# A change to a kernel

A Trainium2 kernel in raw Bass for eight cores. Each change is traced through the code before it is run; then its result is given, and at the end why.

## The inputs

From the reference program:

~~~python
kernel_name = 'mk_macaron_d1_jaxref_1024_c2f859'
def setup_inputs(seed: int = 0):
    np.random.seed(seed)
    _w = jnp.asarray
    def _L0_attn_setup():
        import jax, jax.numpy as jnp
        import numpy as np
        D_MODEL = 1024
        key = jax.random.key(seed)
        kx, kq, kk, kv = jax.random.split(key, 4)
        B, T, D = (4, 2048, D_MODEL)
        bound = np.sqrt(6.0 / D) / np.sqrt(3.0)
        x = jax.random.normal(kx, (B, T, D), dtype=jnp.float32)
        w_q = jax.random.uniform(kq, (D, D), jnp.float32, -bound, bound)
        w_k = jax.random.uniform(kk, (D, D), jnp.float32, -bound, bound)
        w_v = jax.random.uniform(kv, (D, D), jnp.float32, -bound, bound)
        return {'x': x, 'w_q': w_q, 'w_k': w_k, 'w_v': w_v}
    _L0_attn_in = _L0_attn_setup()
    def _L0_ffn_setup():
        import jax, jax.numpy as jnp
        import numpy as np
        EPS = 1e-05
        def _quantize(W):
            gamma = jnp.mean(jnp.abs(W))
            return jnp.clip(jnp.round(W / (gamma + EPS)), -1.0, 1.0)
        key = jax.random.key(seed)
        k_x, k_w1, k_b1, k_w2, k_b2 = jax.random.split(key, 5)
        n_embd = 1024
        d_ff = 4 * n_embd
        B, S = (4, 4096)
        bound1 = 1.0 / np.sqrt(n_embd)
        bound2 = 1.0 / np.sqrt(d_ff)
        x = jax.random.normal(k_x, (B, S, n_embd), dtype=jnp.float32)
        W1 = jax.random.uniform(k_w1, (d_ff, n_embd), jnp.float32, -bound1, bound1)
        b1 = jax.random.uniform(k_b1, (d_ff,), jnp.float32, -bound1, bound1)
        W2 = jax.random.uniform(k_w2, (n_embd, d_ff), jnp.float32, -bound2, bound2)
        b2 = jax.random.uniform(k_b2, (n_embd,), jnp.float32, -bound2, bound2)
        return {'x': x, 'W1': W1, 'b1': b1, 'W2': W2, 'b2': b2}
    _L0_ffn_in = _L0_ffn_setup()
    _d = {
        "L0_attn_x": _L0_attn_in["x"],
        "L0_attn_w_q": _L0_attn_in["w_q"],
        "L0_attn_w_k": _L0_attn_in["w_k"],
        "L0_attn_w_v": _L0_attn_in["w_v"],
        "L0_ffn_W1": _L0_ffn_in["W1"],
        "L0_ffn_b1": _L0_ffn_in["b1"],
        "L0_ffn_W2": _L0_ffn_in["W2"],
        "L0_ffn_b2": _L0_ffn_in["b2"],
    }
    _x0 = _d["L0_attn_x"]
    _d["L0_attn_x"] = jax.random.normal(jax.random.fold_in(jax.random.key(seed), 1), (16, 2048, 1024), dtype=_x0.dtype)
    del _x0
    return _d
~~~

## The kernel

This version passes the check below. Parts that the changes do not touch are left out, as marked.

~~~python
import numpy as np
import ml_dtypes
from contextlib import ExitStack
import concourse.bass as bass
import concourse.mybir as mybir
from concourse.bass_utils import run_bass_kernel_spmd
F32 = mybir.dt.float32
BF16 = mybir.dt.bfloat16
F16 = mybir.dt.float16
FP8 = mybir.dt.float8e4
ALU = mybir.AluOpType
ACTF = mybir.ActivationFunctionType
AX = mybir.AxisListType.X
D = 1024
DC = D // 128
T = 2048
NSEQ = 2
F = 4096
FC = F // 128
FS = F // 512
UT = 4
UPS = T // (UT * 128)
NU = NSEQ * UPS
EPS_LN = 1e-5
EPS_Q = 1e-5
N_CORES = 8
ORDER = [("FA", 0), ("AT", 0)]
for _c in range(NU - 1):
    ORDER += [("FA", _c + 1), ("FB", _c), ("AT", _c + 1)]
ORDER += [("FB", NU - 1)]
QUERIES = "Q0 Q1 Q2 Q3 Q4 Q5 Q6 A0 Q7 A1 V0 B0 "
ENTRY, ENTRIES = {}, []
for _kind, _c in ORDER:
    if (_kind, _c) not in (("FA", 0), ("AT", 0)):
        ENTRY[_kind, _c] = len(ENTRIES)
        ENTRIES += [("V", 0), ("V", 1)] if _kind == "AT" else [("P", _n) for _n in range(7)]
STEPS = (
    QUERIES + "S0 S1 S2 S3 A2 V1 B1 V2 A3 V3 B2 V4 V5 T0 B3 V6 T1 V7 O0 R0 T2 O1 T3 O2 X0 O3",
    QUERIES + "S0 S1 A2 V1 B1 V2 S2 A3 V3 B2 S3 V4 V5 B3 V6 T0 V7 T1 O0 R0 T2 O1 T3 O2 X0 O3",
    QUERIES + "S0 A2 V1 B1 S1 V2 A3 V3 B2 S2 V4 V5 B3 S3 V6 T0 V7 T1 R0 O0 T2 O1 T3 O2 X0 O3",
    QUERIES + "S0 A2 V1 B1 V2 S1 V3 A3 V4 B2 S2 V5 V6 B3 S3 T0 V7 T1 R0 O0 T2 O1 T3 O2 X0 O3",
# ... lines 42 to 53 stand in the diff
        "S3": ("A", (0, 2)), "A22": ("A", (0, 2)), "S4": ("Y", (0, 1))}
BLOCK = {"A11": (0, 0), "S1": (1, 1), "A12": (0, 0), "S2": (0, 1), "S3": (1, 1), "A22": (1, 0), "S4": (0, 1)}
OPENS = ("A11", "S1", "A12")
A_USES, Y_USES = (4, 1, 4, 1), (2, 2)
SEQ = [("P1", 0), ("P2", 0), ("P2", 1), ("P6", 0), ("P5", 0), ("P7", 0)]
for _q in range(1, FS):
    SEQ += [("P1", _q)] + ([("P2", _q + 1)] if _q + 1 < FS else [])
    SEQ += [("P4", _q - 1), ("P6", _q), ("P3", _q - 1), ("P5", _q), ("P7", _q)]
SEQ += [("F", 0), ("P4", FS - 1), ("P3", FS - 1)]
PIECES = (("P1",), ("P2",), ("P6", "P5", "P7"), ("P3", "P4"))
PIECE_END = {"P1": 0, "P2": 1, "P7": 2, "P3": 3}
W1_AT = {"P1": 0, "P2": 1, "P6": 2, "P5": 3, "P7": 4, "P3": 5, "P4": 6}
BLOCKS = [({"P1": "C11", "P7": "C22", "P3": "C12"}[n], q) for n, q in SEQ if n in ("P1", "P7", "P3")]
H_HALF = 1 + max(k for k, (n, q) in enumerate(BLOCKS) if q < FS // 2)
LN_AT = {}
for _i in range(4):
    _k = BLOCKS.index(("C11", 2 * _i))
    LN_AT[_k] = ("first", _i)
    LN_AT[_k + 1 if _i else _k] = ("second", _i) if _i else ("both", _i)
    LN_AT[_k + 3] = ("norm", _i)
    LN_AT[_k + 4] = ("turn", _i)
PASSES = 2 * NU - 1
class Ring:
    def __init__(self, n):
        self.c = [0] * n
        self.p = 0
    def take(self):
# ... lines 81 to 90 left out
    def more(self, uses):
        for b, n in enumerate(uses):
            self.c[b] += n
    def used(self, b):
        return self.c[b]
def products(A, Y):
    at = {}
    for q in range(FS):
        for n in ("P1", "P6", "P7", "P4"):
            at[n, q] = (q % 2, A.again(q % 2))
        at["P2", q] = (2 + q % 2, A.again(2 + q % 2))
        for n in ("P5", "P3"):
            at[n, q] = (q % 2, Y.again(q % 2))
    return at
def build_program():
    nc = bass.Bass("TRN2", target_bir_lowering=False, dynamic_dma_scratch_size=2048)
    x = nc.dram_tensor("x", [NSEQ * T, D], F32, kind="ExternalInput").ap()
    w1t = nc.dram_tensor("w1t", [16, 128, 2048], F32, kind="ExternalInput").ap()
    w2t = nc.dram_tensor("w2t", [16, 128, 2048], F32, kind="ExternalInput").ap()
    wqT = nc.dram_tensor("wqT", [128, DC, D], F32, kind="ExternalInput").ap()
    wkT = nc.dram_tensor("wkT", [2, 128, DC, 512], F32, kind="ExternalInput").ap()
    wv = nc.dram_tensor("wv", [2, 128, DC, 512], F32, kind="ExternalInput").ap()
    b1r = nc.dram_tensor("b1r", [128, FC], F32, kind="ExternalInput").ap()
    b2r = nc.dram_tensor("b2r", [128, D], F32, kind="ExternalInput").ap()
    idm = nc.dram_tensor("id128", [128, 128], BF16, kind="ExternalInput").ap()
    onesf = nc.dram_tensor("onesf", [128, 128], F32, kind="ExternalInput").ap()
    mask = nc.dram_tensor("mask", [128, 128], BF16, kind="ExternalInput").ap()
    out = nc.dram_tensor("out", [NSEQ * T, D], F32, kind="ExternalOutput").ap()
    w1b = nc.dram_tensor("w1b", [FS, 128, 4096], FP8, kind="Internal").ap()
    w1q = nc.dram_tensor("w1q", [FS, 128, 4096], FP8, kind="Internal").ap()
# ... lines 121 to 128 stand in the diff
        return ctx.enter_context(nc.sbuf_tensor(name, shape, dt))
    big = SB("big", [128, 16 * 2048], F32)
    big_bf = big.bitcast(BF16)
    big_h = big.bitcast(F16)
    big_f8 = big.bitcast(FP8)
    def slot(s):
        return big[:, s * 2048:(s + 1) * 2048]
    def w_slot(mat, j):
        if mat == 0 and j % 4 == 0:
            return hb_f[:, j // 4 * 2048:(j // 4 + 1) * 2048]
        return slot(SLOT[j] if mat == 1 else W1_SLOT[j])
    def w_sem(mat, j):
        if mat == 0 and j % 4 == 0:
            return dF[17 + j // 4], 16
        if mat == 0:
            return dF[W1_SLOT[j]], 16
        return dF[SLOT[j]], 32 if j >= 4 else 16
    V0, K0, AV0, XB0, X1 = 0, 4 * 4096, 8 * 4096, 10 * 4096, 11 * 2048
    def V_(j, lo, hi):
        return big_bf[:, V0 + j * D + lo:V0 + j * D + hi]
    def K_(ci, lo, hi):
        return big_bf[:, K0 + ci * T + lo:K0 + ci * T + hi]
    def AV_(h, ci, lo, hi):
        o = AV0 + h * 4096 + ci * 512
        return big_bf[:, o + lo:o + hi]
    rg = SB("rg", [128, 20480], FP8)
    rg_h = rg.bitcast(F16)
    tsum = rg_h[:, 0:3072].rearrange("p (k e) -> p k e", k=3)
    def W1S_(s, fh):
        o = 8192 + s * 4096 + fh * 2048
        return rg[:, o:o + 2048]
    def W1_(s):
        return rg[:, 8192 + s * 4096:8192 + (s + 1) * 4096]
    def W1P_(parity):
        o = 6144 + (1 - parity) * 7168
        return rg[:, o:o + 7168]
    def W2Q_(s):
        return rg[:, 0:8192] if s == 0 else big_f8[:, (12 + s) * 8192:(13 + s) * 8192]
    def W2_(fc, k):
        o = k * 4096 + fc % 8 * 512
        return W2Q_(fc // 8)[:, o:o + 512]
    WQT = big_bf[:, V0:V0 + 8192].rearrange("p (c d) -> p c d", c=DC)
    WKT = [big_bf[:, V0 + 8192 + hf * 4096:V0 + 8192 + (hf + 1) * 4096].rearrange("p (c d) -> p c d", c=DC)
           for hf in range(2)]
    def W2S_(r, fc):
        o = (13 + r) * 8192 + fc * 512
        return big_f8[:, o:o + 512]
    def WV_(c, h, ci):
        if c == 0:
            o = V0 + (1 + h) * 4096
# ... lines 179 to 185 stand in the diff
    def X_(c, i):
        if c % 2 == 0:
            return x03[:, i * D:(i + 1) * D]
        return big[:, X1 + i * D:X1 + (i + 1) * D]
    hb = SB("hb", [128, FC * 512], BF16)
    hb_f = hb.bitcast(F32)
    hb_t = hb[:, :].rearrange("p (f t) -> p f t", f=FC)
    def A_(i, j, pair):
        t = 2 * pair + i
        return hb_t[:, j * 16:(j + 1) * 16, t * 128:(t + 1) * 128]
    s3 = SB("s3", [128, 2, 16, 128], BF16)
    tb = s3.bitcast(FP8).reshape([128, 2, 4096])
    part = s3.bitcast(F32).reshape([128, 4, 2, 256])
    id_h = part.bitcast(F16).reshape([128, 4096])[:, 0:128]
    P1_PART, P7_PART = part[:, 0], part[:, 1]
    def P6_PART(q):
        return part[:, 2 + q % 2]
    def h_(fc, lo, hi):
        return hb[:, fc * 512 + lo:fc * 512 + hi]
    def hq_(q, fh, th):
        o = (4 * q + 2 * fh) * 512
        return hb[:, o:o + 1024].rearrange("p (s t) -> p s t", s=2)[:, :, th * 256:(th + 1) * 256]
    def Q_(co, lo, hi):
        return hb[:, co * 512 + lo:co * 512 + hi]
    def P_(i, lo, hi):
        return hb[:, 4096 + i * 2048 + lo:4096 + i * 2048 + hi]
    def PT_(i, lo, hi):
# ... lines 213 to 223 left out
    def xt_(kind, th, d):
        v = XT[kind == "FB"].rearrange("p (b c i) -> p b c i", c=DC, i=32)
# ... lines 226 to 228 left out
    xm = SB("xm", [128, D], BF16)
    xm_h = xm.bitcast(F16)
    ym = SB("ym", [128, D], BF16)
    ym_h = ym.bitcast(F16)
    b2h = SB("b2h", [128, D], F32)
# ... lines 234 to 247 left out
    rs = SB("rs", [128, UT, 4], F32)
    rsum = SB("rsum", [128, UT], F32)
    ri = SB("ri", [128, UT], F32)
    def PS(name):
        return ctx.enter_context(nc.psum_tensor(name, [128, 512], F32))
    pA = [PS(f"pA{i}") for i in range(4)]
    pY = [PS(f"pY{i}") for i in range(2)]
    pT = [PS(f"pT{i}") for i in range(2)]
    pTb = [t.bitcast(BF16) for t in pT]
    pTh = [t.bitcast(F16) for t in pT]
    pAb = [t.bitcast(BF16) for t in pA]
    def SEM(name):
        return ctx.enter_context(nc.semaphore(name))
    fullA = [SEM(f"fullA{i}") for i in range(4)]
    freeA = [SEM(f"freeA{i}") for i in range(4)]
    fullY = [SEM(f"fullY{i}") for i in range(2)]
    freeY = [SEM(f"freeY{i}") for i in range(2)]
    fullT = [SEM(f"fullT{i}") for i in range(2)]
    freeT = [SEM(f"freeT{i}") for i in range(2)]
    dC = SEM("dC")
    dB2 = SEM("dB2")
    dX = [SEM(f"dX{i}") for i in range(8)]
    dO = [SEM(f"dO{i}") for i in range(8)]
    dF = [SEM(f"dF{i}") for i in range(21)]
    dW1 = [[SEM(f"dW1{i}_{g}") for g in range(4)] for i in range(2)]
    dTS = [SEM(f"dTS{i}") for i in range(4)]
# ... lines 274 to 293 stand in the diff
    dAV = [SEM(f"dAV{i}") for i in range(2)]
    s_abs = SEM("s_abs")
    v_abs = SEM("v_abs")
    v_thr = SEM("v_thr")
    v_rnd = SEM("v_rnd")
    s_q = SEM("s_q")
    v_bn = SEM("v_bn")
    v_st = SEM("v_st")
    s_ln = SEM("s_ln")
    s_rs = SEM("s_rs")
    v_xm = SEM("v_xm")
    g_b2 = SEM("g_b2")
    v_cm = SEM("v_cm")
    v_ng = SEM("v_ng")
    v_rs = SEM("v_rs")
    v_ri = SEM("v_ri")
    def place(c):
        return c % UPS
    def x_sem(c, i):
        return (c % 2) * 4 + i
    def ln_index():
        at, n = {}, 0
        at["LN1", 0] = n
        n += UT
        for kind, c in ORDER:
            if kind == "FA" and c == 0:
                at["LN2", 0] = n
                n += UT
            elif kind == "AT" and c + 1 < NU:
                at["LN1", c + 1] = n
                n += UT
            elif kind == "FA":
                at["LN3", c - 1] = n
                n += UT
            elif kind == "FB" and c + 1 < NU:
                at["LN2", c + 1] = n
                n += UT
            elif kind == "AT":
                at["LN3", c] = n
                n += UT
        return at
# ... lines 335 to 340 left out
    def pass_of(kind, c):
        return [k for k in ORDER if k[0] != "AT"].index((kind, c)) - 1
    def tile_of(which, c, i):
        return LN[which, c] - 2 * UT + i
    def wait_turned(e, which, c):
        u = LN[which, c] // 4
        e.wait_ge(dT[u % 2], 64 * (u // 2))
    def sync_prog(e):
        A, Y = Ring(4), Ring(2)
        def load_x(c, i):
            e.dma_start(out=X_(c, i), in_=x[(c * UT + i) * 128:(c * UT + i + 1) * 128, :]
                        ).then_inc(dX[x_sem(c, i)], 16)
        def ln_write(which, c, i):
            n = tile_of(which, c, i)
            src, dst = (ym, lnk) if which == "LN2" else (ym_h, lnx)
            e.wait_ge(v_tr, n + 1)
            e.dma_start(out=dst[n // 4, (n % 4) * 4:(n % 4 + 1) * 4].rearrange("a j q e -> (a j) (q e)"),
                        in_=src[:, :]).then_inc(dWr, 16)
        def ln_read(which, c):
            n = tile_of(which, c, 0)
            if which == "LN2":
                src = lnk[n // 4]
                dst = xa_bf
            else:
                src = lnx[n // 4]
                dst = XT[which == "LN3"]
            e.wait_ge(dWr, 16 * (n + UT))
            for q in range(4):
                e.dma_start(out=dst[32 * q:32 * q + 32, 0:4096].rearrange("j (a e) -> j a e", a=16),
# ... lines 370 to 376 stand in the diff
            for j in range(16):
                if j == 6:
                    for i in range(UT):
                        load_x(0, i)
                    e.dma_start(out=b2h[:], in_=b2r).then_inc(dB2, 16)
                e.dma_start(out=w_slot(0, j), in_=w1t[j]).then_inc(w_sem(0, j)[0], 16)
            for k in range(4):
                load_w2(k, SLOT[k])
            k = 4
            for j in range(16):
                e.wait_ge(s_q, j + 1)
# ... lines 388 to 428 stand in the diff
            what, k = ENTRIES[n]
            s = 13 + n % 3
            if what == "P":
                e.dma_start(out=big_f8[:, s * 8192:(s + 1) * 8192], in_=w2s[k]).then_inc(dW2[n % 3], 16)
            else:
                e.dma_start(out=big_bf[:, s * 4096:(s + 1) * 4096], in_=wv_d[k].rearrange("p c d -> p (c d)")
                            ).then_inc(dW2[n % 3], 16)
        def load_w1(n, g):
            fs, to, sem = n % FS, W1P_(n % 2), dW1[n % 2][g]
            if g < 2:
                e.dma_start(out=to[:, g * 1024:(g + 1) * 1024], in_=w1b[fs, :, g * 1024:(g + 1) * 1024]
                            ).then_inc(sem, 16)
            elif g == 2:
                e.dma_start(out=to[:, 2048:5120], in_=w1q[fs, :, 0:3072]).then_inc(sem, 16)
            else:
                e.dma_start(out=to[:, 5120:6144], in_=w1q[fs, :, 3072:4096]).then_inc(sem, 16)
                e.dma_start(out=to[:, 6144:7168], in_=w1b[fs, :, 3072:4096]).then_inc(sem, 16)
        def hooks(kind, c):
            if kind == "FA":
                return ("LN3", c - 1) if c > 0 else None
            return ("LN2", c + 1) if c + 1 < NU else None
        def first_loads():
            e.wait_ge(dB, 96)
# ... lines 452 to 458 stand in the diff
            if kind == "FA" and c == 0:
                A.skip(FC)
                return
            at = products(A, Y)
            norm = hooks(kind, c)
            for name, q in SEQ:
                n = pass_of(kind, c) * FS + q + 2
                if name in PIECE_END:
                    b, u = at[name, q]
                    e.wait_ge(fullY[b] if name == "P3" else fullA[b], u)
                    if n < PASSES * FS:
                        load_w1(n, PIECE_END[name])
                if norm and name == "P7" and q % 2 == 1:
                    ln_write(*norm, q // 2)
        def attention(c):
            which, cc = next_norm(c)
            for kind, n in steps(c):
                if kind == "Q":
                    A.take()
                elif kind == "V":
                    b, u = Y.take()
                    if n % 4 == 3 and c > 0:
                        e.wait_ge(fullY[b], u)
                        load_entry(ENTRY["AT", c] + n // 4 + 3)
# ... lines 483 to 489 stand in the diff
                        first_loads()
                elif kind == "S":
                    A.skip(place(c) + 1)
                elif kind == "O":
                    (A, Y)[n % 2].skip(2)
        def ffn2(kind, c):
            if kind == "FA" and c == 0:
                A.skip(4)
                Y.skip(2)
                return
            def store(i, free, b, u):
                e.wait_ge(free[b], u)
                e.dma_start(out=out[(c * UT + i) * 128:(c * UT + i + 1) * 128, :], in_=X_(c, i)
                            ).then_inc(dO[x_sem(c, i)], 16)
            for q, name in enumerate(PRODUCTS):
                ring, full, free = {"A": (A, fullA, freeA), "Y": (Y, fullY, freeY)}[BANK[name][0]]
                (b0, b1) = BANK[name][1]
                u0 = ring.again(b0)
                u1 = ring.again(b1)
                e.wait_ge(full[b1], u1)
                load_entry(ENTRY[kind, c] + q + 3)
                if q == 0 and hooks(kind, c):
                    ln_read(*hooks(kind, c))
                if kind == "FB" and name == "A22":
                    store(1, free, b0, u0)
                    store(3, free, b1, u1)
# ... lines 516 to 524 left out
        for kind, c in ORDER:
# ... lines 526 to 534 left out
    def tensor_prog(e):
        A, Y, R = Ring(4), Ring(2), Ring(2)
# ... lines 537 to 542 left out
        def flipped(which, i, ps, idm):
# ... lines 544 to 546 left out
            for ci in range(DC):
# ... lines 548 to 555 left out
        def last_rows(i):
# ... lines 557 to 561 left out
            for ci in range(DC):
# ... lines 563 to 585 left out
        def product_a():
            e.wait_ge(dQ, 16)
            state["a"] = []
            for n in range(16):
                kb, hf = n % DC, n // DC
                if kb == 0:
                    e.wait_ge(dK[hf], 16)
# ... lines 593 to 595 left out
                for dc in range(DC):
                    m = e.matmul(pA[b][:], WQT[:, dc, kb * 128:(kb + 1) * 128], WKT[hf][:, dc, :],
                                 start=(dc == 0), stop=(dc == DC - 1))
                m.then_inc(fullA[b], 1)
                state["a"].append((b, u))
        def ffn1_direct():
            for b, u in state["rows"]:
                e.wait_ge(freeT[b], u)
            x8 = xa.rearrange("p (b c i) -> p b c i", c=DC, i=32)
            for fc in range(FC):
                if fc % 2 == 0:
                    e.wait_ge(s_q, fc // 2 + 1)
                w = W1S_(fc // 4 % 3, fc // 2 % 2)
                b, u = open_bank(A, freeA)
                for ci in range(DC):
                    o = ci * 256 + fc % 2 * 128
                    m = e.matmul(wide(pA[b], 512), w[:, o:o + 128], x8[:, :, ci, :],
                                 start=(ci == 0), stop=(ci == DC - 1))
# ... lines 614 to 616 left out
        def product1(name, q, at, kind, c):
            b, u = at[name, q]
            n = pass_of(kind, c) * FS + q
# ... lines 620 to 637 left out
        def ffn1(kind, c):
# ... lines 639 to 641 left out
            at = products(A, Y)
            transposed("LN1" if kind == "FA" else "LN3", c)
            for name, q in SEQ:
                if name == "F":
                    for p in (FS // 2 - 2, FS // 2 - 1):
                        b, u = at["P4", p]
                        e.wait_ge(freeA[b], u)
                    e.wait_ge(v_h, 3 * FS * pass_of(kind, c) + H_HALF)
                    product2(kind, c, 0, 0)
                else:
                    product1(name, q, at, kind, c)
# ... lines 653 to 655 left out
        def ffn2(kind, c):
            if kind == "FA" and c == 0:
# ... lines 658 to 667 left out
                for fc, i in order:
                    if fc % 2 == 0 and i == 0:
                        e.wait_ge(s_q, 16 + fc // 2 + 1)
# ... lines 671 to 687 left out
        def product2(kind, c, q, pair):
            name = PRODUCTS[q]
            m0 = state["ff2"]
            sums = {"S1": (1, 2), "S3": (3, 4), "S2": (5, 6), "S4": (7, 8)}
# ... lines 692 to 700 left out
            if name == "S1":
                lhs = s3[:, pair]
            else:
                lhs = A_(*{"A11": (0, 0), "S3": (1, 0), "A12": (0, 1), "S2": (0, 0),
                           "A22": (1, 1), "S4": (0, 1)}[name], pair)
# ... lines 706 to 710 left out
        def attention(c):
# ... lines 712 to 715 left out
            def queries(co):
                if co % 4 == 0 and c == 0:
                    for b, u in state["a"][co // 4 * DC + 4:(co // 4 + 1) * DC]:
                        e.wait_ge(freeA[b], u)
                b, u = open_bank(A, freeA)
                for ci in range(DC):
                    m = e.matmul(pA[b][:], AV_(co // 4, ci, co % 4 * 128, (co % 4 + 1) * 128),
                                 K_(ci, col, col + 512), start=(ci == 0), stop=(ci == DC - 1))
                m.then_inc(fullA[b], 1)
                exp_at["Q", co] = (b, u)
            def scores(i):
                for ch in range(p + 1):
# ... lines 728 to 730 left out
                    for ci in range(DC):
# ... lines 732 to 734 left out
                        m = e.matmul(pA[b][:, 0:w], Q_(ci, i * 128, (i + 1) * 128),
                                     K_(ci, ch * 512, ch * 512 + w),
                                     start=(ci == 0), stop=(ci == DC - 1 and ch < p))
# ... lines 738 to 740 left out
            def values(n):
# ... lines 742 to 748 left out
                for ci in range(DC):
                    m = e.matmul(pY[b][:], K_(ci, col + i * 128, col + (i + 1) * 128),
                                 WV_(c, dh, ci), start=(ci == 0), stop=(ci == DC - 1))
# ... lines 752 to 787 left out
            for kind, n in steps(c):
# ... lines 789 to 794 left out
                elif kind == "T":
# ... lines 796 to 803 left out
        for kind, c in ORDER:
# ... lines 805 to 811 left out
    def vector_prog(e):
        A, Y, R = Ring(4), Ring(2), Ring(2)
# ... lines 814 to 838 left out
        def scaled(which, c, i):
# ... lines 840 to 853 left out
            e.tensor_scalar(flat[:, :], X_(c, i), mv[:, n % 4, 0:1], rstd[:, n % 4:n % 4 + 1],
                            ALU.subtract, ALU.mult).then_inc(v_xm, 1)
        def turn(which, c, i):
# ... lines 857 to 861 left out
            e.transpose(turned[:, :].rearrange("p (q b i) -> p q b i", q=4, b=DC),
                        flat[:, :].rearrange("p (b q j) -> p q b j", b=DC, q=4)).then_inc(v_tr, 1)
        def operand_sums(kind, c):
# ... lines 865 to 870 left out
            if n == 0:
                e.wait_ge(g_t, 4)
                e.wait_ge(dB, 96)
            e.tensor_tensor(ts_(0), xt_(kind, 1, 0), xt_(kind, 0, 0), ALU.subtract).then_inc(v_t, 1)
            e.wait_ge(v_t, n + 1)
            e.tensor_tensor(ts_(1), xt_(kind, 1, 1), ts_(0), ALU.subtract).then_inc(v_t, 1)
            e.tensor_tensor(xt_(kind, 1, 0), xt_(kind, 1, 1), xt_(kind, 1, 0), ALU.subtract).then_inc(v_t, 1)
            e.wait_ge(v_t, n + 2)
            e.tensor_tensor(ts_(2), xt_(kind, 0, 1), ts_(1), ALU.subtract).then_inc(v_t, 1)
        def key_tiles(c):
            wait_turned(e, "LN2", c)
            keys = big_bf[:, K0:K0 + DC * T].rearrange("p (c t) -> p c t", c=DC)
            for i in range(UT):
                o = place(c) * 512 + i * 128
                e.tensor_copy(keys[:, :, o:o + 128].rearrange("p c (b i) -> p b c i", i=32),
                              xa_bf[:, i * 1024:(i + 1) * 1024].rearrange("p (b c i) -> p b c i", c=DC, i=32)
                              ).then_inc(v_k, 1)
        def first_keys(i):
            b, u = A.take()
            keys = big_bf[:, K0:K0 + DC * T].rearrange("p (c t) -> p c t", c=DC)
            e.wait_ge(fullA[b], u)
            e.tensor_copy(keys[:, :, i * 128:(i + 1) * 128], pAb[b][:, :].rearrange("p (c t) -> p c t", c=DC)
                          ).then_inc(freeA[b], 1)
        def last_rows(i):
            b, u = R.take()
            e.wait_ge(fullT[b], u)
            e.tensor_copy(XT[1][:, i * 1024:(i + 1) * 1024].rearrange("p (b c i) -> p c b i", c=DC, i=32),
                          pTh[b][:, :].rearrange("p (c b i) -> p c b i", c=DC, i=32)).then_inc(freeT[b], 1)
            state["last"].append((b, u))
        def first_rows():
            e.wait_ge(dC, 64)
            e.tensor_copy(id_h, id_sb[:]).then_inc(v_id, 1)
            def rows(i):
                b, u = R.take()
                e.wait_ge(fullT[b], u)
                e.tensor_copy(xa[:, i * 1024:(i + 1) * 1024].rearrange("p (b c i) -> p c b i", c=DC, i=32),
                              pTh[b][:, :].rearrange("p (c b i) -> p c b i", c=DC, i=32)).then_inc(freeT[b], 1)
            for i in range(2):
                stats("LN1", 0, i)
            for i in range(2):
                scaled("LN1", 0, i)
            for i in range(2):
                rows(i)
                stats("LN1", 0, i + 2)
                scaled("LN1", 0, i + 2)
            for i in range(2, UT):
                rows(i)
        def scale(mat):
            b, u = Y.take()
            e.wait_ge(fullY[b], u)
            e.reduce_sum(gs[:, mat:mat + 1], pY[b][:, 0:16], axis=AX).then_inc(freeY[b], 1)
            e.wait_ge(freeY[b], u)
            e.tensor_scalar(gm[:, mat:mat + 1], gs[:, mat:mat + 1], 1.0 / (D * F), EPS_Q,
                            ALU.mult, ALU.add).then_inc(v_thr, 1)
            e.wait_ge(v_thr, 2 * mat + 1)
            e.reciprocal(inv[:, mat:mat + 1], gm[:, mat:mat + 1]).then_inc(v_thr, 1)
            e.wait_ge(v_thr, 2 * mat + 2)
        def rounded(mat, j):
            e.tensor_scalar(w_slot(mat, j), w_slot(mat, j), inv[:, mat:mat + 1], MAGIC,
                            ALU.mult, ALU.add).then_inc(v_rnd, 1)
        def w1_sums(k):
# ... lines 932 to 941 stand in the diff
            e.wait_ge(v_w1, 4 * k + 1)
            e.tensor_tensor(s2, s1, f0[:, 0:1024], ALU.subtract, saturate=False).then_inc(v_w1, 1)
            e.wait_ge(v_w1, 4 * k + 3)
            e.tensor_tensor(s4, f0[:, 1024:2048], s2, ALU.subtract, saturate=False).then_inc(v_w1, 1)
        def sum_abs(k):
            sem, count = w_sem(1, k)
            e.wait_ge(sem, count)
            e.reduce_sum(gp[:, 1, k:k + 1], w_slot(1, k), axis=AX, apply_absolute_value=True
                         ).then_inc(v_abs, 1)
        def ffn1(kind, c):
            if kind == "FA":
                which, cc = "LN3", c - 1
                hooks = c > 0
            else:
                which, cc = "LN2", c + 1
                hooks = c + 1 < NU
            if kind == "FA" and c == 0:
                for j in range(3):
                    rounded(0, j)
                for fc in range(FC):
                    if fc == FC - 2:
                        for k in DVE_SUMS:
                            if k >= 12:
                                sum_abs(k)
                        scale(1)
                        rounded(1, 0)
# ... lines 968 to 978 left out
            at = products(A, Y)
            done = 3 * FS * pass_of(kind, c)
            def block(name, q, extra, f_half, t_half, ready):
                nonlocal done
                b, u = at[name, q]
                free, full, ps = (freeY, fullY, pY) if name in ("P5", "P3") else (freeA, fullA, pA)
                e.wait_ge(full[b], u)
                xb, xu = at[ready, q]
# ... lines 987 to 993 left out
            for k, (name, q) in enumerate(BLOCKS):
# ... lines 995 to 998 left out
                else:
                    block("P3", q, P6_PART(q), 0, 1, "P6")
                if hooks and k in LN_AT:
                    what, i = LN_AT[k]
                    {"first": stats_first, "second": stats_second, "both": stats, "norm": scaled, "turn": turn
                     }[what](which, cc, i)
            e.wait_ge(v_h, done)
        def ffn2(kind, c):
            if kind == "FA" and c == 0:
                for j in range(2, 16):
                    rounded(1, j)
                    if j in (5, 9, 13):
                        w1_sums((j - 5) // 4)
                for i in range(UT):
                    ring, free, full, ps = ((A, freeA, fullA, pA), (A, freeA, fullA, pA),
                                            (Y, freeY, fullY, pY), (R, freeT, fullT, pT))[i]
                    e.wait_ge(g_b2, b2_index(kind, c, i))
                    marks = []
                    for dh in range(2):
                        b, u = ring.take()
                        e.wait_ge(full[b], u)
                        xt = X_(c, i)[:, dh * 512:(dh + 1) * 512]
                        e.scalar_tensor_tensor(xt, ps[b][:], 0.5, xt, ALU.mult, ALU.add).then_inc(free[b], 1)
                        marks.append((free, b, u))
                    state["y_of"][c, i] = marks
                    if i > 0:
                        first_keys(i - 1)
# ... lines 1026 to 1034 stand in the diff
            state["ff2"] += 1
            last = {}
            def add(name, pair):
                i, k = BLOCK[name]
                ring, free, full, ps = {"A": (A, freeA, fullA, pA), "Y": (Y, freeY, fullY, pY)}[BANK[name][0]]
                b = BANK[name][1][pair]
                u = ring.again(b)
                if (pair, i, k) in last:
                    f, fb, fu = last[pair, i, k]
                    e.wait_ge(f[fb], fu)
                e.wait_ge(full[b], u)
                xt = X_(c, 2 * pair + i)[:, k * 512:(k + 1) * 512]
                e.scalar_tensor_tensor(xt, ps[b][:], 0.5, xt, ALU.mult, ALU.add).then_inc(free[b], 1)
                last[pair, i, k] = (free, b, u)
            for b in range(4):
                e.wait_ge(freeA[b], A.used(b))
            for pair in range(2):
                e.tensor_tensor(s3[:, pair], A_(1, 0, pair), A_(1, 1, pair), ALU.add).then_inc(v_s, 1)
            for pair in range(2):
                e.wait_ge(v_s, m0 + pair + 1)
                e.tensor_tensor(A_(1, 0, pair), A_(0, 0, pair), A_(1, 0, pair), ALU.subtract).then_inc(v_s, 1)
            for pair in range(2):
                e.wait_ge(g_b2, b2_index(kind, c, 2 * pair + 1))
                add("A11", pair)
                e.wait_ge(v_s, m0 + 4)
                e.tensor_tensor(A_(0, 0, pair), s3[:, pair], A_(0, 0, pair), ALU.subtract).then_inc(v_s, 1)
            for pair in range(2):
                add("S1", pair)
# ... lines 1063 to 1066 left out
            for pair in range(2):
                add("A12", pair)
                e.wait_ge(v_s, m0 + 5 + pair)
                e.tensor_tensor(A_(0, 1, pair), A_(0, 1, pair), A_(0, 0, pair), ALU.subtract).then_inc(v_s, 1)
            for pair in range(2):
                add("S2", pair)
            for pair in range(2):
                add("S3", pair)
            for pair in range(2):
                add("A22", pair)
# ... lines 1077 to 1081 left out
        def attention(c):
# ... lines 1083 to 1137 left out
            for kind, n in steps(c):
# ... lines 1139 to 1144 left out
                elif kind == "T":
# ... lines 1146 to 1160 left out
        for kind, c in ORDER:
# ... lines 1162 to 1166 left out
    def b2_index(kind, c, i):
# ... lines 1168 to 1174 left out
        return seq.index((kind, c)) * UT + i + 1
    def scalar_prog(e):
        A, Y = Ring(4), Ring(2)
# ... lines 1178 to 1195 left out
        def quantize(mat, j):
            e.wait_ge(v_rnd, 16 * mat + j + 1)
            if mat == 0:
                src = w_slot(mat, j)
                fs = j // 2
                dst = W1S_(fs % 3, j % 2)
                if fs >= 3:
                    e.wait_ge(fullA[3], fs - 2)
                    e.wait_ge(dS1[fs % 3], 16 * (fs // 3))
            else:
                src = w_slot(mat, j).rearrange("p (f k d) -> p f k d", f=2, k=2)
                dst = W2Q_(j // 4).rearrange("p (k f d) -> p f k d", k=2, f=8)[:, j % 4 * 2:j % 4 * 2 + 2]
                if j >= 4:
                    e.wait_ge(s_q, 16 + j - 3)
            e.activation(dst, src, ACTF.Sign, bias=mag_ap, saturate=False).then_inc(s_q, 1)
        def ffn1(kind, c):
# ... lines 1212 to 1225 left out
            at = products(A, Y)
            def kept(name, q, dst, f_half, func):
                b, u = at[name, q]
# ... lines 1229 to 1233 left out
            if pass_of(kind, c) == 0:
                for i in range(4):
                    e.wait_ge(dTS[i], 16 * FS // 4)
            for name, q in SEQ:
                if name == "P1":
                    if q > 0:
                        b, u = at["P2", q - 1]
                        e.wait_ge(freeA[b], u)
                    kept("P1", q, P1_PART, 0, ACTF.Identity)
                elif name == "P6":
                    if q > 1:
                        b, u = at["P3", q - 2]
                        e.wait_ge(freeY[b], u)
                    kept("P6", q, P6_PART(q), 0, ACTF.Identity)
                elif name == "P7":
                    if q > 0:
                        b, u = at["P5", q - 1]
# ... lines 1251 to 1296 left out
        def product_a():
            A.skip(UT - 1)
            for n in range(16):
                kb, hf = n % DC, n // DC
# ... lines 1301 to 1304 left out
                e.activation(AV_(hf, kb, 0, 512), pA[b][:], ACTF.Copy, scale=1.0 / 32.0
# ... lines 1306 to 1309 left out
                            in_=wv_d[h].rearrange("p c d -> p (c d)")).then_inc(dAV[h], 16)
        for dst, src in ((id_sb, idm), (mask_sb, mask), (ones_sb, onesf), (b1_sb, b1r)):
            e.dma_start(out=dst[:], in_=src).then_inc(dC, 16)
        e.wait_ge(g_h, 1)
        for j in range(16):
            sum_abs(0, j)
            if j >= 6 and j < 6 + UT:
                inv_std("LN1", 0, j - 6)
        Y.skip(1)
        for kind, c in ORDER:
            if kind == "AT":
                attention(c)
            else:
                ffn1(kind, c)
                ffn2(kind, c)
                if kind == "FA" and c == 0:
                    product_a()
    def gpsimd_prog(e):
        def add_b2(which, c):
            for i in range(UT):
                e.wait_ge(v_xm, LN[which, c] + i + 1)
                e.tensor_tensor(X_(c, i), X_(c, i), b2h[:], ALU.add).then_inc(g_b2, 1)
        e.memset(mag_t[:], -MAGIC)
        e.memset(eps_t[:], EPS_LN).then_inc(g_h, 1)
        e.wait_ge(dB2, 16)
        e.tensor_scalar(b2h[:], b2h[:], 0.5, None, ALU.mult).then_inc(g_h, 1)
# ... lines 1336 to 1357 stand in the diff
            elif kind == "AT":
                add_b2("LN3", c)
            elif kind == "FA" and c > 0:
                add_b2("LN3", c - 1)
    g_h = SEM("g_h")
    eps_t = SB("eps_t", [128, 1], F32)
    eps_ap = eps_t[:]
    mag_t = SB("mag_t", [128, 1], F32)
    mag_ap = mag_t[:]
    with nc.Block() as block:
        block.sync(sync_prog)
        block.gpsimd(gpsimd_prog)
        block.vector(vector_prog)
        block.scalar(scalar_prog)
        block.tensor(tensor_prog)
    ctx.close()
    return nc
def make_in_maps(L0_attn_x, L0_attn_w_q, L0_attn_w_k, L0_attn_w_v,
                 L0_ffn_W1, L0_ffn_b1, L0_ffn_W2, L0_ffn_b2, n_cores=N_CORES):
    xfull = np.asarray(L0_attn_x, np.float32)
    shared = {
        "w1t": np.ascontiguousarray(np.asarray(L0_ffn_W1, np.float32).T
                                    .reshape(DC, 128, 16, 256).transpose(2, 1, 0, 3).reshape(16, 128, 2048)),
        "w2t": np.ascontiguousarray(np.asarray(L0_ffn_W2, np.float32).T
                                    .reshape(16, 2, 128, D).transpose(0, 2, 1, 3).reshape(16, 128, 2048)),
        "wqT": np.ascontiguousarray(np.asarray(L0_attn_w_q, np.float32).T
                                    .reshape(DC, 128, D).transpose(1, 0, 2)),
        "wkT": np.ascontiguousarray(np.asarray(L0_attn_w_k, np.float32).T
                                    .reshape(DC, 128, 2, 512).transpose(2, 1, 0, 3)),
        "wv": np.ascontiguousarray(np.asarray(L0_attn_w_v, np.float32)
                                   .reshape(DC, 128, 2, 512).transpose(2, 1, 0, 3)),
        "b1r": np.ascontiguousarray(np.asarray(L0_ffn_b1, np.float32).reshape(FC, 128).T),
        "b2r": np.ascontiguousarray(np.broadcast_to(
            np.asarray(L0_ffn_b2, np.float32).reshape(1, D), (128, D))),
# ... lines 1392 to 1396 left out
    return [{"x": np.ascontiguousarray(xfull[c * NSEQ:(c + 1) * NSEQ].reshape(NSEQ * T, D)), **shared}
            for c in range(n_cores)]
def kernel(L0_attn_x, L0_attn_w_q, L0_attn_w_k, L0_attn_w_v,
# ... lines 1400 to 1403 left out
    res = run_bass_kernel_spmd(nc, in_maps, core_ids=list(range(N_CORES)))
    outs = [np.asarray(r["out"]) for r in res.results]
    return np.concatenate(outs, axis=0).reshape(16, 2048, 1024)
~~~

## The check

Each version is built for the chip and then run in the instruction-level simulator with its race detector on. The run must end, and the outputs must be finite and agree with the reference within bounds. A version can fail by a data race, a semaphore race, a deadlock, NaN or inf, wrong values, a read of memory that it has not written, or a refusal by the build. The simulator fills memory that was never written with NaN and refuses most reads of bytes that still belong to an earlier tile. The race detector takes semaphore waits and drains, with what follows from them, as order. Queue order serves between TensorE's matmuls and transposes, except in the row-tile case below; on another engine it does not order a compute instruction's write after an earlier compute instruction's read, whatever the distance. It also counts as data races, when nothing orders them, two engines on one PSUM bank and 32-partition quadrant, reads included; two matmuls from different row tiles of one tiling mode into one bank and quadrant; and two Pool instructions in which different Q7 cores both read or both write the same 16 partitions, the cores being counted from each operand's start partition. A wait on an engine's compute instruction covers its earlier compute instructions. Most reads of SBUF or PSUM bytes last written under another tensor's name are refused, padding included.

## Change 1, to the kernel above

~~~diff
--- before.py
+++ after.py
@@ -42,12 +42,12 @@
 )
 LAST = ("Q0 Q1 Q2 Q3 Q4 Q5 Q6 Q7 V0 S0 V1 V2 S1 V3 V4 S2 V5 V6 S3 T0 V7 T1 "
         "O0 A0 T2 B0 O1 A1 P0 T3 B1 O2 A2 P1 B2 O3 A3 B3 P2 P3 X0")
-FREED = [11] + list(range(11))
+FREED = [0, 1, 2, 3, 11] + list(range(4, 11))
 SLOT = [13, 14, 15, 12] + FREED
 W1_SLOT = {j: FREED[j // 4 * 3 + j % 4 - 1] for j in range(16) if j % 4}
 MAGIC = 1.5 * 2 ** 23
 SUM_ORDER = [5, 6, 7, 0, 1, 2, 3, 4]
-SUM_SLOT = [SUM_ORDER[k % 3] % 3 for k in range(FS)]
+SUM_SLOT = [SUM_ORDER[k % 3] % 3 for k in range(6)]
 DVE_SUMS = (3, 7, 11, 15)
 PRODUCTS = ("A11", "S1", "A12", "S2", "S3", "A22", "S4")
 BANK = {"A11": ("A", (0, 2)), "S1": ("Y", (0, 1)), "A12": ("A", (1, 3)), "S2": ("A", (0, 2)),
@@ -121,8 +121,6 @@
     lnx = nc.dram_tensor("lnx", [3 * NU, 16, 32, 4, 256], F16, kind="Internal").ap()
     lnk = nc.dram_tensor("lnk", [3 * NU, 16, 32, 4, 256], BF16, kind="Internal").ap()
     w2s = nc.dram_tensor("w2s", [7, 128, 16 * 512], FP8, kind="Internal").ap()
-    wq_d = nc.dram_tensor("wq_d", [128, DC, D], BF16, kind="Internal").ap()
-    wk_d = nc.dram_tensor("wk_d", [2, 128, DC, 512], BF16, kind="Internal").ap()
     wv_d = nc.dram_tensor("wv_d", [2, 128, DC, 512], BF16, kind="Internal").ap()
     ctx = ExitStack()
     def SB(name, shape, dt):
@@ -179,7 +177,12 @@
         else:
             o = (13 + (ENTRY["AT", c] + h) % 3) * 4096
         return big_bf[:, o + ci * 512:o + (ci + 1) * 512]
-    tb2 = big_f8[:, 10 * 8192:11 * 8192].rearrange("p (a d) -> p a d", a=2)
+    spare = big_f8[:, 2 * K0:2 * K0 + 2 * DC * T].rearrange("p (c b) -> p c b", c=DC)[:, :, 1024:3072]
+    tb2 = [big_f8[:, 80 * 1024:88 * 1024].rearrange("p (c b) -> p c b", c=4), spare[:, 0:4]]
+    def RL_(k):
+        if k < 6:
+            return W1_(SUM_SLOT[k]).rearrange("p (f b) -> p f b", f=2)
+        return spare[:, 2 * k - 8:2 * k - 6]
     def W2B_(j, k, piece):
         return W2Q_(2 * j + piece)[:, k * 4096:(k + 1) * 4096]
     x03 = SB("x03", [128, 4 * D], F32)
@@ -274,20 +277,18 @@
     v_w1 = SEM("v_w1")
     dWr = SEM("dWr")
     v_id = SEM("v_id")
-    dRL = [SEM(f"dRL{i}") for i in range(3)]
+    dRL = [SEM(f"dRL{i}") for i in range(5)]
     v_tr = SEM("v_tr")
     v_t = SEM("v_t")
     v_k = SEM("v_k")
     v_h = SEM("v_h")
     dS1 = [SEM(f"dS1{i}") for i in range(3)]
-    dGQ = SEM("dGQ")
-    dGK = [SEM(f"dGK{i}") for i in range(2)]
     dT = [SEM(f"dT{i}") for i in range(2)]
     dGV = SEM("dGV")
     dQ = SEM("dQ")
     dK = [SEM(f"dK{i}") for i in range(2)]
     dB = SEM("dB")
-    dTB = SEM("dTB")
+    dTB = [SEM(f"dTB{i}") for i in range(2)]
     dW2 = [SEM(f"dW2{i}") for i in range(3)]
     g_t = SEM("g_t")
     v_s = SEM("v_s")
@@ -370,7 +371,8 @@
                             in_=src[:, :, q, :].rearrange("a j e -> j a e")).then_inc(dT[n // 4 % 2], 16)
         def sides_out(n, at):
             e.wait_ge(g_t, 2 * (n + 1))
-            e.dma_start(out=w2s[PRODUCTS.index(at)], in_=tb2.rearrange("p a d -> p (a d)")).then_inc(dTB, 16)
+            e.dma_start(out=w2s[PRODUCTS.index(at)].rearrange("p (c b) -> p c b", c=4), in_=tb2[n % 2]
+                        ).then_inc(dTB[n % 2], 16)
         def load_w2(k, s):
             e.dma_start(out=slot(s), in_=w2t[k]).then_inc(dF[s], 16)
         def start():
@@ -388,41 +390,40 @@
                 if j % 4:
                     load_w2(k, SLOT[k])
                     k += 1
-                if j % 2 == 1:
-                    fs = j // 2
+                for fs in {15: (FS - 3, FS - 2, FS - 1)}.get(j, (j // 2,) if j % 2 and j // 2 < FS - 3 else ()):
                     e.dma_start(out=w1b[fs], in_=W1_(fs % 3)).then_inc(dS1[fs % 3], 16)
+            def reload(k):
+                fs = SUM_ORDER[k]
+                e.wait_ge(dS1[fs % 3], 16 * len([f for f in range(FS) if f % 3 == fs % 3]))
+                e.dma_start(out=RL_(k), in_=w1b[fs].rearrange("p (f b) -> p f b", f=2)).then_inc(dRL[k - 3], 16)
             def sums_out(k):
                 e.wait_ge(v_w1, 4 * (k + 1))
                 e.dma_start(out=w1q[SUM_ORDER[k]], in_=sum_buffer(k)).then_inc(dTS[k % 4], 16)
-                if k + 3 < FS:
-                    fs = SUM_ORDER[k + 3]
-                    e.wait_ge(dS1[fs % 3], 16 * len([f for f in range(FS) if f % 3 == fs % 3]))
-                    e.dma_start(out=W1_(SUM_SLOT[k]), in_=w1b[fs]).then_inc(dRL[k % 3], 16)
             sums_out(0)
+            reload(3)
+            sums_out(1)
+            reload(4)
             e.wait_ge(s_q, 16 + 9)
-            e.wait_ge(dGQ, 16)
-            e.dma_start(out=WQT, in_=wq_d).then_inc(dQ, 16)
-            for hf in range(2):
-                e.wait_ge(dGK[hf], 16)
-                e.dma_start(out=WKT[hf], in_=wk_d[hf]).then_inc(dK[hf], 16)
-            sums_out(1)
             for i in range(UT):
                 load_x(1, i)
             sums_out(2)
+            reload(5)
             e.wait_ge(s_q, 32)
+            reload(6)
+            reload(7)
             for j, k, at in ((0, 0, "A11"), (1, 0, "A12"), (1, 1, "S4")):
                 for piece in range(2):
                     e.dma_start(out=w2s[PRODUCTS.index(at), :, piece * 4096:(piece + 1) * 4096],
                                 in_=W2B_(j, k, piece)).then_inc(dB, 16)
             sides_out(0, "S3")
+            sums_out(3)
             sides_out(1, "S1")
-            for k in range(3, FS):
+            for k in range(4, FS):
                 sums_out(k)
             for i in range(4):
                 e.wait_ge(dTS[i], 16 * FS // 4)
             for g in range(4):
                 load_w1(0, g)
-            sides_out(2, "S2")
         def load_entry(n):
             if n >= len(ENTRIES):
                 return
@@ -452,7 +453,9 @@
             e.wait_ge(g_t, 4)
             for g in range(4):
                 load_w1(1, g)
-            e.wait_ge(dTB, 64)
+            sides_out(3, "A22")
+            for i in range(2):
+                e.wait_ge(dTB[i], 32)
             for n in range(3):
                 load_entry(n)
         def ffn1(kind, c):
@@ -483,7 +486,7 @@
                 elif kind == "B" and c + 1 < NU:
                     ln_write(which, cc, n)
                     if c == 0 and n == 1:
-                        sides_out(3, "A22")
+                        sides_out(2, "S2")
                 elif kind == "R":
                     ln_read(which, cc)
                     if c == 0:
@@ -932,10 +935,10 @@
             if k == 0:
                 e.wait_ge(fullA[3], FC // 4)
             if k >= 3:
-                e.wait_ge(dRL[k % 3], 16 * (k // 3))
+                e.wait_ge(dRL[k - 3], 16)
             if k >= 4:
                 e.wait_ge(dTS[k % 4], 16 * (k // 4))
-            f0, f1 = W1_(SUM_SLOT[k])[:, 0:2048], W1_(SUM_SLOT[k])[:, 2048:4096]
+            f0, f1 = RL_(k)[:, 0], RL_(k)[:, 1]
             s2, s1, s3_, s4 = [sum_buffer(k)[:, m * 1024:(m + 1) * 1024] for m in range(4)]
             e.tensor_tensor(s1, f1[:, 0:1024], f1[:, 1024:2048], ALU.add, saturate=False).then_inc(v_w1, 1)
             e.tensor_tensor(s3_, f0[:, 0:1024], f1[:, 0:1024], ALU.subtract, saturate=False).then_inc(v_w1, 1)
@@ -1026,9 +1029,10 @@
                     stats("LN2", 0, i)
                     scaled("LN2", 0, i)
                 A.skip(5)
+                w1_sums(3)
                 first_keys(UT - 1)
                 A.skip(11)
-                for k in range(3, FS):
+                for k in range(4, FS):
                     w1_sums(k)
                 return
             m0 = 8 * state["ff2"]
@@ -1336,22 +1340,26 @@
         e.wait_ge(g_h, 2)
         add_b2("LN1", 0)
         e.wait_ge(dF[SLOT[15]], 32)
-        e.dma_start(out=wq_d, in_=wqT).then_inc(dGQ, 16)
-        for hf in range(2):
-            e.dma_start(out=wk_d[hf], in_=wkT[hf]).then_inc(dGK[hf], 16)
         for dh in range(2):
             e.dma_start(out=wv_d[dh], in_=wv[dh]).then_inc(dGV, 16)
+        e.wait_ge(s_q, 16 + 6)
+        e.dma_start(out=WQT, in_=wqT).then_inc(dQ, 16)
+        for hf in range(2):
+            e.wait_ge(s_q, 16 + 7 + hf)
+            e.dma_start(out=WKT[hf], in_=wkT[hf]).then_inc(dK[hf], 16)
         e.wait_ge(s_q, 32)
-        n = 0
-        for at, plus, minus in (("S3", (1, 1), (0, 1)), ("S1", (0, 1), (0, 0)), ("S2", (1, 1), None),
-                                ("A22", (1, 0), None)):
-            if n > 0:
-                e.wait_ge(dTB, 16 * n)
+        for n, (plus, minus) in enumerate((((1, 1), (0, 1)), ((0, 1), (0, 0)), ((1, 1), None), ((1, 0), None))):
+            if n == 2:
+                e.wait_ge(v_w1, 4 * FS)
+            if n >= 2:
+                e.wait_ge(dTB[n % 2], 16)
             for piece in range(2):
-                x1 = W2B_(*minus, piece) if minus else tb2[:, piece]
-                e.tensor_tensor(tb2[:, piece], W2B_(*plus, piece), x1, ALU.subtract, saturate=False
-                                ).then_inc(g_t, 1)
-            n += 1
+                half = slice(2 * piece, 2 * piece + 2)
+                if not minus:
+                    e.wait_ge(g_t, 2 * n - 1 + piece)
+                x1 = W2B_(*minus, piece).rearrange("p (c b) -> p c b", c=2) if minus else tb2[1 - n % 2][:, half]
+                e.tensor_tensor(tb2[n % 2][:, half], W2B_(*plus, piece).rearrange("p (c b) -> p c b", c=2), x1,
+                                ALU.subtract, saturate=False).then_inc(g_t, 1)
         for kind, c in ORDER:
             if kind == "AT" and c + 1 < NU:
                 add_b2("LN1", c + 1)
~~~

### Trace

1. The hunks, in order.
 - `FREED` now runs 0,1,2,3,11,4..10, which renumbers `SLOT` and `W1_SLOT`. `SUM_SLOT` shrinks to six entries.
 - The DRAM tensors `wq_d` and `wk_d` go.
 - `tb2` becomes two buffers. `spare` is a new view of `big`, and `RL_(6)` and `RL_(7)` lie in it.
 - `dRL` grows from 3 to 5 and `dTB` from 1 to 2. `dGQ` and two `dGK` go, so the semaphore total is unchanged.
 - `sides_out` picks `tb2[n % 2]` and `dTB[n % 2]`.
 - `start()`: the last three `w1b` stores move to j=15, `reload(k)` is split from `sums_out`, and the WQT/WKT loads leave sync.
 - `first_loads` now issues S-side 3 and waits both `dTB`. `sides_out(2)` moves into attention 0.
 - `w1_sums` reads `RL_(k)` under `dRL[k - 3]`. `w1_sums(3)` moves ahead of `first_keys(UT - 1)`.
 - gpsimd casts `wqT`/`wkT` straight into SBUF and alternates `tb2` buffers.

2. Slot map. `SLOT[4..15]` = 0,1,2,3,11,4,5,6,7,8,9,10. `W1_SLOT` for j = 1,2,3,5,6,7,9,10,11,13,14,15 gives the same list. So the k-th `load_w2` after a non-multiple-of-4 j refills exactly the slot that W1 tile j left, behind `e.wait_ge(s_q, j + 1)`. `w_sem` asks 16 and then 32 of the same `dF`, which agrees.

3. Do WQT and WKT overwrite unread W2 tiles? WQT is slots 0 and 1 (tiles 4 and 5), and gpsimd waits `s_q` 16+6, so tiles 0..5 are signed. WKT[0] is slot 2 (tile 6, wait 16+7); WKT[1] is slot 3 (tile 7, wait 16+8). The DVE reads and in-place rounding precede through `v_rnd`. The F32-to-BF16 cast is issued from GpSimd, where the Trainium skill's DMA page places casting DMAs. `product_a` still waits `dQ` and `dK[hf]`, one increment of 16 each. The removed waits guarded only the DRAM copies.

4. Does `load_x(1, i)` still fit? It writes slots 11 and 12. Slot 12 is tile 3 and slot 11 is now tile 8. The retained `e.wait_ge(s_q, 16 + 9)` covers tiles 0..8 exactly.

5. Late `w1b` stores. At odd j up to 9, fs 0..4 go out; at 15, fs 5,6,7. `quantize` of fs=6 wants `dS1[0]` ≥ 32, so fs 0 (j=1) and 3 (j=7). fs=7 wants `dS1[1]` ≥ 32, so fs 1 (j=3) and 4 (j=9). fs=5 wants `dS1[2]` ≥ 16, fs 2 (j=5). None needs a store deferred to j=15, so no cycle forms.

6. Reload targets. `reload(3)` fills rg slot 2 after `v_w1` ≥ 4 (`w1_sums(0)` read it, itself behind `fullA[3]` ≥ 8). `reload(4)` fills slot 0 after 8, and `reload(5)` slot 1 after 12. The matrices read are 0,1,2, with `dS1` totals 48,48,32.
 Can the store of fs=5 still be reading slot 2 at `reload(3)`? The wait there is on `dS1[0]`=48, whose last contributor, fs=6, follows fs=5 on the same queue. The DMA page says that within one queue of one engine a later completion implies earlier reads finished. Both transfers span 128 partitions, hence the same 16 engines. For slot 0 (fs=6) and slot 1 (fs=7), `dS1[0]` and `dS1[1]` have been waited already.

7. The `spare` bytes. K starts at byte 32768, with eight rows of 4096 bytes; `spare` takes bytes 1024..3071 of each, tokens 512..1535. `first_keys` writes tokens 0..511, bytes 0..1023: disjoint. `tb2[1]` is rows 0..3 (slots 4,5, tiles 9,10); `RL_(6)` is rows 4,5 (slot 6, tile 11); `RL_(7)` is rows 6,7 (slot 7, tile 12). Every writer there follows `s_q` ≥ 32. `tb2[0]` is byte 81920, slot 10, tile 15, under the same wait. Shapes: `RL_` is [128,2,2048] and a `tb2` half [128,2,2048] = 4096 bytes, matching the rearranged `W2B_` operand.

8. When is `spare` taken back? `key_tiles(1)` writes tokens 512..1023 after `wait_turned("LN2", 1)`. That `ln_read` is issued by sync in FB 0, after `first_loads` waited `dTB[0]` and `dTB[1]` ≥ 32. Sync had also waited `v_w1` ≥ 32 in `sums_out(7)`, so the DVE's own reads of `RL_(6)` and `RL_(7)` are ordered by semaphore, not merely by queue.

9. The gpsimd loop.
 - n=0: (1,1)−(0,1) into buffer 0, `g_t` 1,2.
 - n=1: (0,1)−(0,0) into buffer 1, `g_t` 3,4.
 - n=2: (1,1)−buffer 1 into buffer 0, waits `dTB[0]` ≥ 16 and `g_t` ≥ 3, then ≥ 4.
 - n=3: (1,0)−buffer 0 into buffer 1, waits `dTB[1]` ≥ 16 and `g_t` ≥ 5, then ≥ 6.
 The products are those of the old in-place chain. The overwrite of buffer 1 at n=3 follows both its store and the n=2 read of the same half. All operands start at partition 0, so each Q7 core keeps its own partitions. `sides_out(2)` and `(3)` wait `g_t` 6 and 8; each `dTB` has its second increment only after gpsimd met 16.

10. Early reclaim of W2. `load_w1(1, g)` writes rg 6144..13311, overlapping `W2Q_(0)`; `dB` ≥ 96 and `g_t` ≥ 4 end the stores' and Pool's reads of it, since n=2 and 3 use only `W2Q_(2)` and `W2Q_(3)`. `load_entry(0..2)` follows both `dTB` waits, which follow `g_t` 8.

11. Deadlock hunt. DVE's `w1_sums(3)` waits `dRL[0]`, issued after only `v_w1` ≥ 4. `w1_sums(4)` and `(5)` need `dRL[1]` and `dRL[2]`, behind `v_w1` 8 and 12. `w1_sums(6)` needs `dRL[3]`, behind `s_q` 32. `w1_sums(7)` needs `dTS[3]` from `sums_out(3)`, behind `sides_out(0)`, which needs `g_t` ≥ 2, and gpsimd n=0 waits only `s_q` 32. gpsimd then holds at `v_w1` ≥ 32, yet everything sync needs before that (`g_t` ≥ 4) is already out. `product_a` needs `s_q` 24 through the gpsimd DMAs, and quantization does not depend on `product_a`. No cycle.

12. `w1_sums(3)` before `first_keys(3)`: the lines of `sum_buffer` are left out. The printed `w1_sums` guards buffers 0..3 alike with only the `k == 0` wait, and buffers 0..2 were already written before the tile loop. Nothing printed places buffer 3 in a tile that `first_keys(3)` needs.

13. No fault was found. The riskiest new access is the second operand buffer and the reloads inside the K area; `e.wait_ge(s_q, 32)` closes the start, and the `dTB` waits of 32 plus `wait_turned` close the end. What remains is the unseen `sum_buffer`. The forecast is that the version should pass.

Verdict before the run: it passes the check (chance of passing: 85 in 100).

### Result

The version passed the check. It also gave the right result on a Trainium2 chip.

## Why change 1 passed

A near version failed with a data race:

~~~text
RaceCondition: Single-core race (core 0)
READ(big) without proper synchronization with prior op WRITE(big) which is Pool instruction #19, but this READ is only synchronized with Pool instructions through #18.
Prior Instruction I-1899 :  PL TensorTensor out=[dt.float8e4@big_set+33792:[[131072, 128], [4096, 2], [1, 2048]]] in=[dt.float8e4@rg_set+4096:[[20480, 128], [1, 4096]], dt.float8e4@rg_set:[[20480, 128], [1, 4096]]] op=AluOpType.subtract  update:S[g_t]++1
[cut]
~~~

From that version to this one:

~~~diff
--- before.py
+++ after.py
@@ -1356,4 +1356,6 @@
             for piece in range(2):
                 half = slice(2 * piece, 2 * piece + 2)
+                if not minus:
+                    e.wait_ge(g_t, 2 * n - 1 + piece)
                 x1 = W2B_(*minus, piece).rearrange("p (c b) -> p c b", c=2) if minus else tb2[1 - n % 2][:, half]
                 e.tensor_tensor(tb2[n % 2][:, half], W2B_(*plus, piece).rearrange("p (c b) -> p c b", c=2), x1,
~~~

The easiest break is the third gpsimd difference. With two `tb2` buffers, n=2 reads `tb2[1]`, which n=1 has just written on the same Pool queue.

The near version's message names I-1899: output at byte 33792 of `big`, which is 32768+1024, the first half of `tb2[1]`. Its inputs are rg bytes 4096 and 0, `W2B_(0, 1, 0)` and `W2B_(0, 0, 0)`. So it is n=1, piece 0, raising `g_t` to 3. The reader is not named, but it must be n=2, piece 0: the only other printed read of that half before n=3 rewrites it is `sides_out(1)`, which waits `g_t` ≥ 4, and the added lines touch only n=2 and n=3.

Without the added wait, `dTB[0]` ≥ 16 reaches only `sides_out(0)`, which waited `g_t` ≥ 2. `v_w1` ≥ 32 reaches no further: `w1_sums(7)` needs `sums_out(3)`, issued before `sides_out(1)`. That agrees with "only synchronized with Pool instructions through #18". The added `e.wait_ge(g_t, 2 * n - 1 + piece)` asks 3 and 4 at n=2, 5 and 6 at n=3, exactly the producing counts. The old single buffer was covered by `e.wait_ge(dTB, 16 * n)` behind the preceding store.

The rule comes from the message: Pool queue order does not order a read after an earlier write. Here each Q7 core would read its own partitions; harm of the near version on a chip is not run.

The trace in hindsight. One slip, without effect on the verdict: step 1 says that the last three `w1b` stores move to j=15, but fs=7 already went out there, so only fs=5 and fs=6 move. No other false step was found. Step 9 decided it: it recounted the `g_t` waits 3, 4, 5, 6 and paired the n=2 read with buffer 1 and the n=3 read with buffer 0. Step 13 put the second operand buffer first among the risks but credited the `s_q` and `dTB` waits, leaving out the `g_t` waits of step 9 that the near version shows to be needed.

Step 12 rested on the left-out `sum_buffer`, step 8 on the left-out call of `key_tiles`, and step 11 on left-out calls of `quantize`. The pass settles these for the checker, and the chip run gave the right result. It also settles step 6 for the checker: `dS1[0]` at 48 suffices for the earlier fs=5 store.

To carry over. When an in-place chain of Pool instructions is split over two buffers, recount which Pool instruction each store's semaphore still covers. A read of the other buffer needs a wait or an explicit drain that covers its own producer, such as a wait on that producer's count.
